# A change to a kernel

A Trainium2 kernel in raw Bass. Each change is traced through the code before it is run; then its result is given, and at the end why.

## The inputs

The reference program's inputs, by name, type and shape:

~~~text
x: float32 [128, 128, 128]
adj: float32 [128, 128, 128]
nodemask: float32 [128, 128]
L0_gnn_W1: float32 [5, 128, 256]
L0_gnn_b1: float32 [5, 256]
L0_gnn_W2: float32 [5, 256, 128]
L0_gnn_b2: float32 [5, 128]
L0_gnn_fusion_w: float32 [5]
L0_ffn_Wg: float32 [8, 128]
L0_ffn_bg: float32 [8]
L0_ffn_W1: float32 [8, 512, 128]
L0_ffn_b1: float32 [8, 512]
L0_ffn_W2: float32 [8, 128, 512]
L0_ffn_b2: float32 [8, 128]
L1_gnn_W: float32 [128, 128]
L1_gnn_b: float32 [128]
L1_ffn_sW1: float32 [128, 128]
L1_ffn_sb1: float32 [128]
L1_ffn_sW2: float32 [128, 128]
L1_ffn_sb2: float32 [128]
L1_ffn_sW3: float32 [128, 128]
L1_ffn_sb3: float32 [128]
L1_ffn_eW1: float32 [4, 128, 128]
L1_ffn_eb1: float32 [4, 128]
L1_ffn_eW2: float32 [4, 128, 64]
L1_ffn_eb2: float32 [4, 64]
L1_ffn_eW3: float32 [4, 64, 128]
L1_ffn_eb3: float32 [4, 128]
L1_ffn_gW: float32 [128, 4]
L1_ffn_gb: float32 [4]
~~~

## The kernel

This version passes the check below. Parts that the changes do not touch are left out, as marked.

~~~python
import numpy as np
import concourse.bass as bass
from concourse import mybir
from contextlib import ExitStack
F32 = mybir.dt.float32
F16 = mybir.dt.float16
F32R = mybir.dt.float32r
I32 = mybir.dt.int32
ALU = mybir.AluOpType
ACT = mybir.ActivationFunctionType
AX = mybir.AxisListType
P = 128
B = 128
N = P
D = P
R = 4
W = R * P
GROUPS = [list(range(25)), [0, 1, 2, 3, 4, 5, 6, 7, 8], [0, 9, 10, 11, 12, 13, 14], [6, 7, 8, 12, 13, 14],
          [3, 4, 5, 9, 10, 11]]
GN = [len(g) for g in GROUPS]
GPT = [P // n for n in GN]
GB = [-(-(-(-B // k)) // R) for k in GPT]
GOFF = [sum(GN[:g]) for g in range(len(GROUPS))]
GR = sum(GN)
NGB = sum(GB)
GHID = 256
E0 = 8
H0 = 512
HC = H0 // P
TILE = 512
NT = (2 * B * N + E0 * (TILE - 1)) // TILE
NTP = NT + NT % 2
NCOL = NTP * R
EW = HC * P + HC * D + HC + 2
E1 = 4
KV = 97
GWID = GHID + 2 * D + 2 + D
BIG = -3.0e38
def consts():
    i = np.arange(P)
    ident = np.eye(P, dtype=np.float32)
# ... lines 42 to 45 left out
    before = (i[:, None] < i[None, :]).astype(np.float32)
# ... lines 47 to 51 left out
        np.broadcast_to(np.arange(P, dtype=np.float32), (P, P)),
# ... lines 53 to 57 left out
        np.broadcast_to(np.arange(P, dtype=np.float32), (P, P)),
# ... lines 59 to 66 left out
CF_W = CF_J + NTP
CH_U, CH_1, CH_I, CH_H = 0, P, 2 * P, 3 * P
CH_W = 3 * P + NCOL
def build(nc, x_tok, x_grp, a_grp, w_grp, fus, wg, bg, w_exp, a_t, w_gcn, b_gcn, mask_t,
          w_s, b_s, e_w1, e_w2, e_w3, b_e, b_out, gw, gb, cf_d, ch_d, sel_d, selp_d, out):
    xln_d = nc.dram_tensor("xln_scratch", (B * N, D), F32, kind="Internal").ap()
    y_d = nc.dram_tensor("expert_rows_scratch", (NTP * TILE, D), F32, kind="Internal").ap()
    c_d = [nc.dram_tensor(f"group_rows_scratch{g}", (GB[g] * R * GPT[g] * GN[g], D), F32, kind="Internal").ap()
           for g in range(len(GROUPS))]
    top = ExitStack()
    with top:
        def alloc(ctx, name, shape, dt=F32):
            return ctx.enter_context(nc.sbuf_tensor(name, shape, dt))
        def bank(ctx, name, shape, dt=F32):
            return ctx.enter_context(nc.psum_tensor(name, shape, dt))
        def sem(name):
            return top.enter_context(nc.semaphore(name))
        def pair(name):
            return [sem(name + "_even"), sem(name + "_odd")]
        def turns(eng, n, body):
            body(0, 0, True, False)
            body(0, 1, True, True)
            with eng.Fori(2, n - 1, 2) as i:
                body(i, 0, True, True)
                body(i, 1, True, True)
            body(n, 0, False, True)
        def turns3(eng, n, body):
            body(0, 0, True, False, False)
            body(0, 1, True, True, False)
            with eng.Fori(2, n - 1, 2) as i:
                body(i, 0, True, True, True)
                body(i, 1, True, True, True)
            body(n, 0, False, True, True)
            body(n, 1, False, False, True)
# ... lines 101 to 104 left out
        ident = cf[:, CF_ID:CF_ID + P]
# ... lines 106 to 112 left out
        with ExitStack() as ctx:
# ... lines 114 to 171 left out
            with nc.Block() as block:
# ... lines 173 to 177 left out
                    def load(j):
                        sp.dma_start(xg[j % 2][:, :, :], x_grp[j]).then_inc(loaded[j % 2], 16)
                        sp.dma_start(ag[j % 2][:, :, :], a_grp[j]).then_inc(loaded[j % 2], 16)
                        sp.dma_start(wj[j % 2][:, :], w_grp[j]).then_inc(loaded[j % 2], 16)
# ... lines 182 to 204 left out
                @block.gpsimd
                def _(pool):
                    nc.gpsimd.memset(mhalf[:, :], -0.5).then_inc(half_set, 1)
                    pool.wait_ge(half_set, 1)
                    with pool.Fori(0, NGB - 1, 2) as i:
                        for p in range(2):
                            pool.wait_ge(pre_ready, i + p + 1)
                            nc.gpsimd.tensor_tensor(root[p][:, :], pre[p][:, :], mhalf[:, :], ALU.pow)\
                              .then_inc(root_done, 1)
# ... lines 214 to 238 left out
                def _(pe):
                    def body(i, p, front, back):
                        j = i + p
                        q = 1 - p
                        if front:
                            pe.wait_ge(a_ready, j + 1)
                            for k in range(R):
                                last = nc.tensor.matmul(p_deg[:, k:k + 1], ag[p][:, k, :], ones[:, :],
# ... lines 247 to 284 left out
                def _(dve):
# ... lines 286 to 302 left out
                    def body(i, p, front, back):
                        j = i + p
                        q = 1 - p
                        if front:
                            dve.wait_ge(loaded[p], 24 * i + 48)
                            nc.vector.tensor_tensor(ag[p][:, :, :], ag[p][:, :, :],
                                                    ident.unsqueeze(1).to_broadcast([P, R, P]), ALU.add)\
                              .then_inc(a_ready, 1)
                            for k in range(R):
                                last = nc.vector.bn_stats(st[p][:, k, :], xg[p][:, k, :])
# ... lines 313 to 366 left out
        with ExitStack() as ctx:
# ... lines 368 to 378 left out
            NB = B // R
# ... lines 380 to 391 left out
            with nc.Block() as block:
                @block.sync
                def _(sp):
                    sp.dma_start(sel[:, :], sel_d).then_inc(c_loaded, 16)
                    sp.dma_start(wgt[:, :], wg).then_inc(c_loaded, 16)
                    def load(j, p):
                        for g in range(len(GROUPS)):
                            src = c_d[g][0:B * GN[g], :].rearrange("(b n) d -> n b d", n=GN[g])
                            sp.dma_start(ct[p][GOFF[g]:GOFF[g] + GN[g], :, :], src[:, bass.ds(R * j, R), :])\
                              .then_inc(loaded[p], 16)
                    def store(j, p):
                        sp.wait_ge(xl_ready, j + 1)
                        sp.dma_start(xln_d.rearrange("(b n) d -> n b d", n=N)[:, bass.ds(R * j, R), :],
                                     xl[p][:, :, :]).then_inc(stored[p], 16)
# ... lines 406 to 414 left out
                    for p in range(2):
                        sp.wait_ge(stored[p], 8 * NB + 1)
                @block.gpsimd
                def _(pool):
                    with pool.Fori(0, NB - 1, 2) as i:
                        for p in range(2):
                            pool.wait_ge(pre_ready, i + p + 1)
                            nc.gpsimd.tensor_tensor(root[p][:, :], pre[p][:, :], mhalf[:, 0:R], ALU.pow)\
                              .then_inc(root_done, 1)
                @block.scalar
                def _(act):
                    def body(i, p, front, back):
                        j = i + p
                        if back:
                            act.wait_ge(t_done, j)
                            nc.scalar.activation(xt[1 - p][:, :], p_t[:, :, :].rearrange("p r d -> p (r d)"), ACT.Copy)\
                              .then_inc(xt_ready, 1)
                    turns(act, NB, body)
                @block.tensor
                def _(pe):
                    def body(i, p, front, back):
# ... lines 436 to 444 left out
                        if back:
                            pe.wait_ge(xl_ready, j)
                            for k in range(R):
                                last = nc.tensor.transpose(p_t[:, k, :], xl[q][:, k, :], ident)
                            last.then_inc(t_done, 1)
                            pe.wait_ge(xt_ready, j)
# ... lines 451 to 454 left out
                    pe.wait_ge(c_loaded, 32)
                    turns(pe, NB, body)
                @block.vector
                def _(dve):
                    dve.sem_inc(stored[0], 1)
                    dve.sem_inc(stored[1], 1)
                    def body(i, p, front, back):
# ... lines 462 to 475 left out
                        if front:
# ... lines 477 to 487 left out
                            nc.vector.tensor_scalar(pre[p][:, :], mv[p][:, :, 1], 1e-5, None, ALU.add)\
                              .then_inc(pre_ready, 1)
                    turns(dve, NB, body)
        with ExitStack() as ctx:
            lg = alloc(ctx, "lg", [P, B, E0])
# ... lines 493 to 539 left out
            with nc.Block() as block:
                @block.sync
                def _(sp):
                    sp.dma_start(bgs[:, :], bg).then_inc(c_loaded, 16)
                @block.gpsimd
                def _(pool):
                    nc.gpsimd.memset(zero[:, :], 0.0).then_inc(zero_set, 1)
                @block.scalar
                def _(act):
                    act.wait_ge(dif_ready, 1)
                    nc.scalar.activation(dif[:, :], dif[:, :], ACT.Exp).then_inc(exp_done, 1)
# ... lines 551 to 582 left out
                def _(dve):
                    count = [0]
                    def step(ins):
                        count[0] += 1
                        ins.then_inc(s, 1)
                        dve.wait_ge(s, count[0])
                    pri = cf[:, CF_PRI:CF_PRI + E0].unsqueeze(1).to_broadcast([P, B, E0])
                    flat = lambda t: t[:, :, :].rearrange("p b e -> p (b e)")
                    dve.wait_ge(c_loaded, 16)
                    h = B // 2
                    nc.vector.tensor_tensor(lg[:, 0:h, :], p_lg[:, 0:h * E0].rearrange("p (b e) -> p b e", e=E0),
                                            bgs[:, :].unsqueeze(1).to_broadcast([P, h, E0]), ALU.add)
                    step(nc.vector.tensor_tensor(lg[:, h:B, :],
                                                 p_lg[:, h * E0:B * E0].rearrange("p (b e) -> p b e", e=E0),
                                                 bgs[:, :].unsqueeze(1).to_broadcast([P, h, E0]), ALU.add))
                    src = lg
                    for k in range(2):
                        step(nc.vector.tensor_reduce(top_s[k][:, :], src[:, :, :], AX.X, ALU.max))
                        step(nc.vector.tensor_tensor(wide[:, :, :], src[:, :, :],
                                                     top_s[k][:, :].unsqueeze(2).to_broadcast([P, B, E0]),
                                                     ALU.is_equal))
                        step(nc.vector.tensor_tensor(wide[:, :, :], wide[:, :, :], pri, ALU.mult))
                        step(nc.vector.tensor_reduce(pm[:, :], wide[:, :, :], AX.X, ALU.max))
                        step(nc.vector.tensor_tensor(mask[k][:, :, :], wide[:, :, :],
                                                     pm[:, :].unsqueeze(2).to_broadcast([P, B, E0]), ALU.is_equal))
                        if k == 0:
                            step(nc.vector.scalar_tensor_tensor(flat(lg), flat(mask[0]), BIG, flat(lg),
# ... lines 610 to 615 left out
                    nc.vector.tensor_copy(tot[:, :], p_tot[:, 0:E0]).then_inc(tot_ready, 1)
                    nc.vector.tensor_tensor(tu[:, :, :], p_tot[:, 0:E0].unsqueeze(2).to_broadcast([P, E0, B]),
                                            ch[:, CH_U:CH_U + P].unsqueeze(1).to_broadcast([P, E0, B]), ALU.mult)\
                      .then_inc(tu_ready, 1)
                    dve.wait_ge(cnt_done, 1)
# ... lines 621 to 623 left out
                    step(nc.vector.tensor_copy(ntl[:, :], cnt_i[:, :]))
                    step(nc.vector.tensor_tensor(b8[:, :, :], ntl[:, :].unsqueeze(1).to_broadcast([P, E0, E0]),
                                                 cf[:, CF_B8:CF_B8 + E0 * E0].rearrange("p (a b) -> p a b", b=E0),
                                                 ALU.mult))
# ... lines 628 to 630 left out
                    step(nc.vector.tensor_tensor(tge[:, :, :],
                                                 cf[:, CF_J:CF_J + NTP].unsqueeze(2).to_broadcast([P, NTP, E0]),
                                                 end[:, :].unsqueeze(1).to_broadcast([P, NTP, E0]), ALU.is_ge))
                    step(nc.vector.tensor_reduce(tex[:, :], tge[:, :, :], AX.X, ALU.add))
                    step(nc.vector.tensor_scalar(texp[:, :], tex[:, :], float(E0 - 1), None, ALU.min))
                    for hb in range(2):
                        dve.wait_ge(rank_done, hb + 1)
                        e = slice(hb * E0 // 2, (hb + 1) * E0 // 2)
                        step(nc.vector.tensor_tensor(posf[:, e, :], p_rank[:, e, :],
                                                     base_r[:, e].unsqueeze(2).to_broadcast([P, E0 // 2, B]), ALU.add))
                    for k in range(2):
                        step(nc.vector.tensor_tensor(wide[:, :, :], mask[k][:, :, :],
# ... lines 643 to 656 left out
                    def one_hots(j, p):
                        for k in range(2):
                            m = 2 * p + k
                            nc.vector.tensor_scalar(lp[m][:, :], iota, lo_f[:, k, bass.ds(j, 1)],
                                                    cf[:, CF_P:CF_P + 1], ALU.is_equal, ALU.mult)
                            nc.vector.tensor_scalar(lt[m][:, :], iota, lo_f[:, k, bass.ds(j, 1)],
                                                    cf[:, bass.ds(j + CF_T, 1)], ALU.is_equal, ALU.mult)
                            last = nc.vector.tensor_scalar(hh[m][:, :], iota_h, hi_f[:, k, bass.ds(j, 1)], None,
                                                           ALU.is_equal)
                        last.then_inc(hot_ready, 1)
# ... lines 667 to 677 left out
        with ExitStack() as ctx:
# ... lines 679 to 686 left out
            p_x = bank(ctx, "p_ex", [P, R, D])
            p_h = [bank(ctx, f"p_eh{c}", [P, W]) for c in range(HC)]
            p_y = [bank(ctx, f"p_ey{p}", [P, W]) for p in range(2)]
            p_yo = bank(ctx, "p_eyo", [P, R, D])
# ... lines 691 to 694 left out
            wc_ready = sem("e_wc_ready")
            gathered = pair("e_gathered")
            idx_ready = sem("e_idx_ready")
            x_done = sem("e_x_done")
# ... lines 699 to 706 left out
            with nc.Block() as block:
                @block.sync
                def _(sp):
                    sp.dma_start(wall[:, :, :], w_exp).then_inc(w_loaded, 16)
                    dst = y_d.rearrange("(t p) d -> p t d", p=P)
                    with sp.Fori(0, NTP - 1, 2) as i:
                        for p in range(2):
                            sp.wait_ge(yo_ready, i + p + 1)
                            sp.dma_start(dst[:, bass.ds((i + p) * R, R), :], yo[p][:, :, :]).then_inc(stored[p], 16)
                    for p in range(2):
                        sp.wait_ge(stored[p], 8 * NTP + 1)
                @block.gpsimd
                def _(pool):
                    def gather(j, p):
                        nc.gpsimd.tensor_copy(idx[p][:, :], ids[:, bass.ds(j * R, R)]).then_inc(idx_ready, 1)
                        pool.wait_ge(idx_ready, j + 1)
                        pool.sem_inc(passed, 1)
                        for k in range(R):
                            pool.indirect_dma_start(
                                out=xg[p][:, k, :], out_offset=None, in_=xln_d,
                                in_offset=bass.IndirectOffsetOnAxis(ap=idx[p][:, k:k + 1], axis=0))\
                                .then_inc(gathered[p], 16)
                    gather(0, 0)
                    gather(1, 1)
                    with pool.Fori(2, NTP - 1, 2) as i:
                        for p in range(2):
                            pool.wait_ge(x_done, i + p - 1)
                            gather(i + p, p)
                @block.scalar
                def _(act):
                    def evacuate(j, p):
                        act.wait_ge(x_done, j + 1)
                        nc.scalar.activation(xt[p][:, :], p_x[:, :, :].rearrange("p r d -> p (r d)"), ACT.Copy)\
                          .then_inc(xt_ready, 1)
                    def hidden(j, p):
                        for c in range(HC):
                            act.wait_ge(h_done, HC * j + c + 1)
                            nc.scalar.activation(ht[p][:, c, :], p_h[c][:, :], ACT.Relu,
                                                 bias=wc[p][:, CB1 + c:CB1 + c + 1]).then_inc(ht_ready, 1)
                    evacuate(0, 0)
# ... lines 747 to 754 left out
                def _(pe):
                    def transpose_x(j, p, half):
                        pe.wait_ge(gathered[p], half * 16 * R + 16 * R)
                        for k in range(R):
                            last = nc.tensor.transpose(p_x[:, k, :], xg[p][:, k, :], ident)
                        last.then_inc(x_done, 1)
                    def up(j, p, c):
                        nc.tensor.matmul(p_h[c][:, :], w1(p, c), xt[p][:, :], start=True, stop=True).then_inc(h_done, 1)
                    def down(j, p, c):
                        pe.wait_ge(ht_ready, HC * j + c + 1)
                        last = nc.tensor.matmul(p_y[p][:, :], w2(p, c), ht[p][:, c, :], start=(c == 0),
                                                stop=(c == HC - 1))
                        if c == HC - 1:
                            last.then_inc(y_done, 1)
                    def transpose_y(j, p):
                        pe.wait_ge(yt_ready, j + 1)
                        for k in range(R):
                            last = nc.tensor.transpose(p_yo[:, k, :], yt[p][:, k * P:(k + 1) * P], ident)
                        last.then_inc(yo_done, 1)
                    def turn(i, p, after, before):
# ... lines 775 to 783 left out
                        if after:
                            if isinstance(i, int):
                                transpose_x(j + 1, 1 - p, (j + 1) // 2)
                            else:
                                pe.wait_ge(gathered[1 - p], (i + 2 * p) * (8 * R) + 16 * R)
                                for k in range(R):
                                    last = nc.tensor.transpose(p_x[:, k, :], xg[1 - p][:, k, :], ident)
                                last.then_inc(x_done, 1)
                        down(j, p, 2)
# ... lines 793 to 808 left out
                    def take(j, p):
                        e = dve.value_load(texp[0:1, bass.ds(j, 1)], min_val=0, max_val=E0 - 1)
                        nc.vector.tensor_copy(wc[p][:, :], wall[:, bass.ds(e, 1), :].rearrange("p a w -> p (a w)"))\
                          .then_inc(wc_ready, 1)
                    def rows(i, p):
                        j = i + p
                        dve.wait_ge(y_done, j + 1)
                        nc.vector.tensor_scalar(yt[p][:, :], p_y[p][:, :], wc[p][:, CB1 + HC:CB1 + HC + 1], None,
                                                ALU.add).then_inc(yt_ready, 1)
                    def turned(i, p):
                        j = i + p
                        dve.wait_ge(yo_done, j + 1)
                        dve.wait_ge(stored[p], 8 * i + 1)
                        nc.vector.tensor_copy(yo[p][:, :, :], p_yo[:, :, :]).then_inc(yo_ready, 1)
# ... lines 823 to 834 left out
        with ExitStack() as ctx:
            NB = B // R
            wgcn = alloc(ctx, "wgcn", [P, D])
            bgcn = alloc(ctx, "bgcn", [P, D])
            maskt = alloc(ctx, "maskt", [P, B])
            ws = alloc(ctx, "ws", [P, 3 * P])
            bs = alloc(ctx, "bs", [P, 2])
            w1 = alloc(ctx, "w1", [P, E1, P])
            w2 = alloc(ctx, "w2", [P, E1, P // 2])
            w3 = alloc(ctx, "w3", [P, 2, D])
            be = alloc(ctx, "be", [P, E1 + 2])
            vraw = alloc(ctx, "vraw", [KV, R, D])
            vout = alloc(ctx, "vout", [KV, R, D], F32R)
# ... lines 848 to 851 left out
            ones = alloc(ctx, "ones_l", [P, 1])
            at = [alloc(ctx, f"at{p}", [P, R, P]) for p in range(2)]
            yg = [alloc(ctx, f"yg{p}", [P, 2, R, D]) for p in range(2)]
            idx = [alloc(ctx, f"idx{p}", [P, 2, R], I32) for p in range(2)]
# ... lines 856 to 866 left out
            gr = alloc(ctx, "gr", [P, R, D])
            hs = [alloc(ctx, f"hs{k}", [P, W]) for k in range(2)]
            he = [alloc(ctx, f"he{e}", [P, W]) for e in range(E1)]
            rp = [alloc(ctx, f"rp{k}", [P, W]) for k in range(2)]
            rc = [alloc(ctx, f"rc{k}", [P, W]) for k in range(2)]
# ... lines 872 to 876 left out
            sv = [alloc(ctx, f"sv{k}", [P, R]) for k in range(8)]
            p_h = [bank(ctx, f"p_lh{k}", [P, W]) for k in range(2)]
            p_t = bank(ctx, "p_lt", [P, R, D])
            p_hl = bank(ctx, "p_hl", [P, R, D])
# ... lines 881 to 884 left out
            LG, CT = 16, P
# ... lines 886 to 889 left out
            cw_s = sem("l_cw_s")
            a_loaded = pair("l_a_loaded")
            gathered = pair("l_gathered")
            idx_ready = sem("l_idx_ready")
            a_ready = sem("l_a_ready")
            x2_ready = sem("l_x2_ready")
            deg_done = sem("l_deg_done")
# ... lines 897 to 902 left out
            weigh = sem("l_weigh_steps")
            sx = sem("l_router_steps")
            xn_ready = [sem(f"l_xn_ready{k}") for k in range(2)]
            t_done = sem("l_t_done")
            x3t_ready = sem("l_x3t_ready")
            x4t_ready = sem("l_x4t_ready")
            hl_done = sem("l_hl_done")
            gg_ready = sem("l_gg_ready")
            ag_done = sem("l_ag_done")
            gr_ready = sem("l_gr_ready")
            lg_done = sem("l_lg_done")
            d_ready = sem("l_d_ready")
            exp_done = sem("l_exp_done")
            cw_ready = sem("l_cw_ready")
            ct_done = sem("l_ct_done")
            cwt_ready = sem("l_cwt_ready")
            cb_done = sem("l_cb_done")
            h_done = sem("l_h_done")
            h_ready = sem("l_h_ready")
            rc_ready = sem("l_rc_ready")
            out_done = sem("l_out_done")
            out_ready = sem("l_out_ready")
            stored = pair("l_stored")
            NC = 13
            with nc.Block() as block:
                @block.sync
                def _(sp):
                    def load(j, p):
                        sp.dma_start(at[p][:, :, :], a_t[:, bass.ds(R * j, R), :]).then_inc(a_loaded[p], 16)
                    def store(j, p):
                        sp.wait_ge(out_ready, j + 2)
                        sp.dma_start(out.rearrange("b n d -> n b d")[:, bass.ds(R * j, R), :], outx[p][:, :, :])\
                          .then_inc(stored[p], 16)
                    load(0, 0)
                    load(1, 1)
                    for dst, src in ((wgcn[:, :], w_gcn), (bgcn[:, :], b_gcn), (maskt[:, :], mask_t),
                                     (ws[:, :], w_s), (bs[:, :], b_s), (w1[:, :, :], e_w1), (w2[:, :, :], e_w2),
                                     (w3[:, :, :], e_w3), (be[:, :], b_e), (vraw[:, :, :], b_out),
                                     (gws[:, :], gw), (gbs[:, :], gb), (selraw[:, :, :, :], selp_d)):
                        sp.dma_start(dst, src).then_inc(c_loaded, 16)
                    sp.wait_ge(ag_done, 1)
                    load(2, 0)
                    with sp.Fori(0, NB - 5, 2) as i:
                        for p in range(2):
                            sp.wait_ge(ag_done, i + p + 2)
                            load(i + p + 3, 1 - p)
                            store(i + p, p)
                    sp.wait_ge(ag_done, NB - 2)
                    load(NB - 1, 1)
                    for j in range(NB - 4, NB):
                        store(j, j % 2)
                    for p in range(2):
                        sp.wait_ge(stored[p], 8 * NB + 1)
                @block.gpsimd
                def _(pool):
                    def gather(j, p):
                        nc.gpsimd.tensor_copy(idx[p][:, :, :], pos_i[:, :, bass.ds(R * j, R)]).then_inc(idx_ready, 1)
                        pool.wait_ge(idx_ready, j + 1)
                        pool.sem_inc(passed, 1)
                        for c in range(2):
                            for k in range(R):
                                pool.indirect_dma_start(
                                    out=yg[p][:, c, k, :], out_offset=None, in_=y_d,
                                    in_offset=bass.IndirectOffsetOnAxis(ap=idx[p][:, c, k:k + 1], axis=0))\
                                    .then_inc(gathered[p], 16)
                    def roots(n, k):
                        pool.wait_ge(pre_ready[k], n)
                        w = (2 - k) * R
                        nc.gpsimd.tensor_tensor(root[k][:, 0:w], pre[k][:, 0:w], mhalf[:, 0:w], ALU.pow)\
                          .then_inc(root_done[k], 1)
                    gather(0, 0)
                    gather(1, 1)
                    roots(1, 0)
                    pool.wait_ge(x2_ready, 2)
                    gather(2, 0)
                    with pool.Fori(1, NB - 4, 2) as i:
                        for p in range(2):
                            j = i + p
                            roots(j, 1)
                            roots(j + 1, 0)
                            pool.wait_ge(x2_ready, 2 * j + 2)
                            gather(j + 2, 1 - p)
                    roots(NB - 3, 1)
                    roots(NB - 2, 0)
                    pool.wait_ge(x2_ready, 2 * (NB - 3) + 2)
                    gather(NB - 1, 1)
                    for j in (NB - 2, NB - 1):
                        roots(j, 1)
                        roots(j + 1, 0)
                    roots(NB, 1)
                @block.scalar
                def _(act):
                    act.sem_inc(stored[0], 1)
                    act.sem_inc(stored[1], 1)
                    act.wait_ge(c_loaded, 16 * NC)
                    act.wait_ge(set_, 2)
                    def relu(c, u, dst, bias):
                        act.wait_ge(h_done, 8 * c + u + 1)
                        nc.scalar.activation(dst, p_h[u % 2][:, :], ACT.Relu, bias=bias).then_inc(h_ready, 1)
                    def normalise(j, k, scale):
                        act.wait_ge(nb_ready[k], j + 1)
                        act.sem_inc(passed, 1)
                        for r in range(R):
                            last = nc.scalar.activation(
                                xn[k][:, r, :], xtok[:, bass.ds(R * j + r, 1), :].rearrange("p a d -> p (a d)"),
                                ACT.Identity, scale=scale[:, r:r + 1], bias=nb[k][:, r:r + 1])
                        last.then_inc(xn_ready[k], 1)
                    def body(i, p, first, middle, back):
                        j = i + p
                        if middle:
                            act.wait_ge(t_done, 2 * j - 1)
                            nc.scalar.activation(x3t[:, :], flat(p_t), ACT.Copy).then_inc(x3t_ready, 1)
                        if back:
                            relu(j - 2, 0, he[0][:, :], be[:, 0:1])
                            act.wait_ge(d_ready, 2 * j - 3)
                            nc.scalar.activation(sm[1][:, :, :], sm[1][:, :, :], ACT.Exp).then_inc(exp_done, 1)
                            relu(j - 2, 1, he[1][:, :], be[:, 1:2])
                            relu(j - 2, 2, he[2][:, :], be[:, 2:3])
                        if middle:
                            act.wait_ge(ag_done, j)
                            for k in range(R):
                                last = nc.scalar.activation(gr[:, k, :], p_ag[:, k, :], ACT.Relu, scale=dm[:, k:k + 1])
                            last.then_inc(gr_ready, 1)
                        if back:
                            act.wait_ge(d_ready, 2 * j - 2)
                            nc.scalar.activation(sv[4][:, :], sv[4][:, :], ACT.Exp).then_inc(exp_done, 1)
                            relu(j - 2, 3, he[3][:, :], be[:, 3:4])
                            relu(j - 2, 4, hs[0][:, :], bs[:, 0:1])
                            relu(j - 2, 5, rp[0][:, :], be[:, E1:E1 + 1])
                            relu(j - 2, 6, rp[1][:, :], be[:, E1 + 1:E1 + 2])
                            act.wait_ge(ct_done, j - 1)
                            nc.scalar.activation(cwt[0:3 * R * E1, :], p_sm[0:3 * R * E1, CT:CT + P], ACT.Copy)\
                              .then_inc(cwt_ready, 1)
                            relu(j - 2, 7, hs[1][:, :], bs[:, 1:2])
                        if middle:
                            normalise(j - 1, 1, root[1])
                            act.wait_ge(t_done, 2 * j)
                            nc.scalar.activation(x4t[:, :], flat(p_t), ACT.Copy).then_inc(x4t_ready, 1)
                        if first:
                            normalise(j, 0, rd)
                    turns3(act, NB, body)
                @block.tensor
                def _(pe):
                    def product(c, u, mms):
                        pe.wait_ge(h_ready, 8 * c + u + 1)
                        for dst, lhs, rhs in mms:
                            last = nc.tensor.matmul(dst, lhs, rhs, start=True, stop=True)
                        last.then_inc(h_done, 1)
                    def spread(dst, pair_):
                        for k in range(R):
                            last = nc.tensor.matmul(dst[:, k, :], selp[:, k, pair_, :], cwt[0:2 * R * E1, :],
                                                    start=True, stop=True)
                        last.then_inc(cb_done, 1)
                    def up(c, e):
                        product(c, e, [(p_h[e % 2][:, :], w1[:, e, :], x4t[:, :])])
                    def second(c, u, pair_):
                        a = 2 * pair_
                        product(c, u, [(p_h[u % 2][0:64, :], w2[:, a, :], he[a][:, :]),
                                       (p_h[u % 2][64:128, :], w2[:, a + 1, :], he[a + 1][:, :])])
                    def body(i, p, first, middle, back):
                        j = i + p
                        c = j - 2
                        q = 1 - p
                        if middle:
                            pe.wait_ge(xn_ready[0], j)
                            for k in range(R):
                                last = nc.tensor.transpose(p_t[:, k, :], xn[0][:, k, :], ident)
                            last.then_inc(t_done, 1)
                        if back:
                            up(c, 0)
                        if middle:
                            pe.wait_ge(x3t_ready, j)
                            for k in range(R):
                                last = nc.tensor.matmul(p_hl[:, k, :], x3t[:, k * P:(k + 1) * P], wgcn[:, :],
                                                        start=True, stop=True)
                            last.then_inc(hl_done, 1)
                        if first:
                            pe.wait_ge(a_ready, j + 1)
                            for k in range(R):
                                last = nc.tensor.matmul(p_sm[:, k:k + 1], at[p][:, k, :], ones[:, :],
                                                        start=True, stop=True)
                            last.then_inc(deg_done, 1)
                        if back:
                            up(c, 1)
                            up(c, 2)
                        if middle:
                            pe.wait_ge(gg_ready, j)
                            for k in range(R):
                                last = nc.tensor.matmul(p_ag[:, k, :], at[q][:, k, :], gg[:, k, :],
                                                        start=True, stop=True)
                            last.then_inc(ag_done, 1)
                        if back:
                            up(c, 3)
                            product(c, 4, [(p_h[0][:, :], ws[:, 0:P], x4t[:, :])])
                        if back:
                            second(c, 5, 0)
                            second(c, 6, 1)
                            pe.wait_ge(cw_ready, j - 1)
                            nc.tensor.transpose(p_sm[:, CT:CT + P],
                                                cws[:, :, :, :].rearrange("p c r e -> p (c r e)").bitcast(F32),
                                                ident).then_inc(ct_done, 1)
                            product(c, 7, [(p_h[1][:, :], ws[:, P:2 * P], hs[0][:, :])])
                            pe.wait_ge(cwt_ready, j - 1)
                            spread(p_cb, 0)
                            spread(p_hl, 1)
                            pe.wait_ge(out_ready, c + 1)
                            nc.tensor.matmul(flat(p_out), cwt[:, :], flat(vout), start=True, stop=False)
                            pe.wait_ge(h_ready, 8 * c + 10)
                            for k in range(R):
                                nc.tensor.matmul(p_out[:, k, :], hs[1][:, k * P:(k + 1) * P], ws[:, 2 * P:3 * P],
                                                 start=False, stop=False)
                        if middle:
                            pe.wait_ge(xn_ready[1], j)
                            for k in range(R):
                                last = nc.tensor.transpose(p_t[:, k, :], xn[1][:, k, :], ident)
                            last.then_inc(t_done, 1)
                        if back:
                            for u in range(2):
                                pe.wait_ge(rc_ready, 2 * c + u + 1)
                                for k in range(R):
# ... lines 1123 to 1132 left out
                    pe.wait_ge(c_loaded, 16 * NC)
                    turns3(pe, NB, body)
                @block.vector
                def _(dve):
                    dve.sem_inc(h_ready, 2)
                    dve.sem_inc(out_ready, 1)
                    nc.vector.memset(ones[:, :], 1.0).then_inc(set_, 1)
                    nc.vector.memset(outx[1][:, 0, :], 1.0)
                    nc.vector.memset(outx[0][:, 0, :], 0.0).then_inc(v_s, 1)
                    dve.wait_ge(v_s, 1)
                    nc.vector.tensor_copy(cwt[:, :], outx[1][0:KV, 0, :])
                    nc.vector.tensor_copy(cws[:, :, :, :].rearrange("p c r e -> p (c r e)"), outx[0][:, 0, :])\
                      .then_inc(set_, 1)
                    dve.wait_ge(c_loaded, 16 * NC)
                    nc.vector.tensor_copy(selp[:, :, :, :], selraw[:, :, :, :])
                    nc.vector.tensor_copy(vout[:, :, :], vraw[:, :, :]).then_inc(v_s, 1)
                    dve.wait_ge(v_s, 2)
                    for a, b in ((32, 64), (96, 97)):
                        hi = vout[a:b, :, :].bitcast(F32)
                        nc.vector.tensor_tensor(vout[a:b, :, :], vraw[a:b, :, :], hi, ALU.subtract)\
                          .then_inc(set_, 1)
                    SX = 17
                    pri = cf[:, CF_PRI + E0 - E1:CF_PRI + E0].unsqueeze(1).to_broadcast([P, R, E1])
                    over = lambda v: v[:, :].unsqueeze(2).to_broadcast([P, R, E1])
                    row = lambda j, r: xtok[:, bass.ds(R * j + r, 1), :].rearrange("p a d -> p (a d)")
                    def largest(src, v):
                        return nc.vector.tensor_reduce(v[:, :], src[:, :, :], AX.X, ALU.max)
                    def same(dst, src, v):
                        return nc.vector.tensor_tensor(dst[:, :, :], src[:, :, :], over(v), ALU.is_equal)
                    def times(dst, src, w):
                        return nc.vector.tensor_tensor(dst[:, :, :], src[:, :, :], w, ALU.mult)
                    def body(i, p, first, middle, back):
                        j = i + p
                        b = j - 1
                        def router(ins):
                            ins.then_inc(sx, 1)
                        def after(n):
                            dve.wait_ge(sx, SX * (j - 2) + n)
                        def choice(c, r):
                            ins = nc.vector.scalar_tensor_tensor(row(j, r), yg[p][:, c, r, :],
                                                                 prob[:, c, bass.ds(R * j + r, 1)], row(j, r),
                                                                 ALU.mult, ALU.add)
                            if r == R - 1:
                                ins.then_inc(x2_ready, 1)
                        def gcn_rows(r):
                            ins = nc.vector.scalar_tensor_tensor(gg[:, r, :], bgcn[:, :],
                                                                 root[0][:, R + r:R + r + 1], p_hl[:, r, :],
                                                                 ALU.mult, ALU.add)
                            if r == R - 1:
                                ins.then_inc(gg_ready, 1)
                        def stats(n, k, r):
                            ins = nc.vector.bn_stats(st[k][:, r, :], row(n, r))
                            if r == R - 1:
                                ins.then_inc(ln[k], 1)
                        if back:
                            dve.wait_ge(lg_done, j - 1)
                            router(nc.vector.tensor_tensor(sm[0][:, :, :],
                                                           p_sm[:, LG:LG + R * E1].rearrange("p (r e) -> p r e", e=E1),
                                                           gbs[:, :].unsqueeze(1).to_broadcast([P, R, E1]), ALU.add))
                        if first:
                            dve.wait_ge(a_loaded[p], 8 * i + 16)
                            nc.vector.tensor_tensor(at[p][:, :, :], at[p][:, :, :],
                                                    ident.unsqueeze(1).to_broadcast([P, R, P]), ALU.add)\
                              .then_inc(a_ready, 1)
                        if back:
                            after(1)
                            router(largest(sm[0], sv[0]))
                        if first:
                            dve.wait_ge(gathered[p], 64 * i + 128)
                            choice(0, 0)
                        if back:
                            after(2)
                            nc.vector.tensor_tensor(sm[1][:, :, :], sm[0][:, :, :], over(sv[0]), ALU.subtract)\
                              .then_inc(d_ready, 1)
                        if first:
                            choice(0, 1)
                            choice(0, 2)
                        if middle:
                            dve.wait_ge(hl_done, j)
                            gcn_rows(0)
                            gcn_rows(1)
                        if back:
                            dve.wait_ge(exp_done, 2 * j - 3)
                            router(nc.vector.tensor_reduce(sv[1][:, :], sm[1][:, :, :], AX.X, ALU.add))
                        if middle:
                            gcn_rows(2)
                        if back:
                            after(3)
                            router(nc.vector.reciprocal(sv[1][:, :], sv[1][:, :]))
                        if middle:
                            gcn_rows(3)
                        if back:
                            after(4)
                            router(times(sm[2], sm[1], over(sv[1])))
                        if first:
                            choice(0, 3)
                        if back:
                            after(5)
                            router(largest(sm[2], sv[2]))
                        if first:
                            dve.wait_ge(deg_done, j + 1)
                            nc.vector.tensor_scalar(pre[0][:, R:2 * R], p_sm[:, 0:R], 1e-8, None, ALU.add)
                            dve.wait_ge(x2_ready, 2 * j + 1)
                            choice(1, 0)
                        if back:
                            after(6)
                            router(same(sm[4], sm[2], sv[2]))
                        if first:
                            choice(1, 1)
                        if back:
                            after(7)
                            router(times(sm[4], sm[4], pri))
                        if first:
                            choice(1, 2)
                        if back:
                            after(8)
                            router(largest(sm[4], sv[7]))
                        if first:
                            choice(1, 3)
                        if back:
                            after(9)
# ... lines 1254 to 1366 left out
                        if back:
                            dve.wait_ge(out_done, j - 1)
                            dve.wait_ge(stored[p], 8 * i - 15)
                            nc.vector.tensor_tensor(outx[p][:, :, :], xtok[:, bass.ds(R * (j - 2), R), :],
                                                    p_out[:, :, :], ALU.add).then_inc(out_ready, 1)
                    turns3(dve, NB, body)
def layout(x, adj, nodemask, L0_gnn_W1, L0_gnn_b1, L0_gnn_W2, L0_gnn_b2, L0_gnn_fusion_w, L0_ffn_Wg, L0_ffn_bg,
           L0_ffn_W1, L0_ffn_b1, L0_ffn_W2, L0_ffn_b2, L1_gnn_W, L1_gnn_b, L1_ffn_sW1, L1_ffn_sb1, L1_ffn_sW2,
# ... lines 1375 to 1400 left out
        np.zeros((P, E0, 1), f)], axis=2)
# ... lines 1402 to 1419 left out
def kernel(**inputs):
    import concourse.bacc as bacc
    from concourse.bass_utils import run_bass_kernel_spmd
    nc = bacc.Bacc("TRN2", target_bir_lowering=False, num_devices=1)
    arrays, args = {}, []
    for name, a in layout(**{k: np.asarray(v) for k, v in inputs.items()}).items():
        arrays["in_" + name] = np.ascontiguousarray(a)
        args.append(nc.dram_tensor("in_" + name, a.shape, mybir.dt.from_np(a.dtype), kind="ExternalInput").ap())
    out = nc.dram_tensor("out_0", (B, N, D), F32, kind="ExternalOutput").ap()
    build(nc, *args, out)
    r = run_bass_kernel_spmd(nc, [arrays], core_ids=[0])
    return r.results[0]["out_0"]
~~~

## The check

Each version is built for the chip and then run in the instruction-level simulator with its race detector on. The run must end, and the outputs must be finite and agree with the reference within bounds. A version can fail by a data race, a semaphore race, a deadlock, NaN or inf, wrong values, a read of memory that it has not written, or a refusal by the build. The simulator fills memory that was never written with NaN and refuses most reads of bytes that still belong to an earlier tile. The race detector takes semaphore waits and drains, with what follows from them, as order. Queue order serves between TensorE's matmuls and transposes, except in the row-tile case below; on another engine it does not order a compute instruction's write after an earlier compute instruction's read, whatever the distance. It also counts as data races, when nothing orders them, two engines on one PSUM bank and 32-partition quadrant, reads included; two matmuls from different row tiles of one tiling mode into one bank and quadrant; and two Pool instructions in which different Q7 cores both read or both write the same 16 partitions, the cores being counted from each operand's start partition. A wait on an engine's compute instruction covers its earlier compute instructions. Most reads of SBUF or PSUM bytes last written under another tensor's name are refused, padding included.

## Change 1, to the kernel above

~~~diff
--- before.py
+++ after.py
@@ -923,6 +923,7 @@
             out_done = sem("l_out_done")
             out_ready = sem("l_out_ready")
             stored = pair("l_stored")
+            SX = 17
             NC = 13
             with nc.Block() as block:
                 @block.sync
@@ -965,27 +966,37 @@
                                     out=yg[p][:, c, k, :], out_offset=None, in_=y_d,
                                     in_offset=bass.IndirectOffsetOnAxis(ap=idx[p][:, c, k:k + 1], axis=0))\
                                     .then_inc(gathered[p], 16)
+                    def plus_one(j, p, n):
+                        pool.wait_ge(a_loaded[p], n)
+                        nc.gpsimd.tensor_tensor(at[p][:, :, :], at[p][:, :, :],
+                                                ident.unsqueeze(1).to_broadcast([P, R, P]), ALU.add)\
+                          .then_inc(a_ready, 1)
                     def roots(n, k):
                         pool.wait_ge(pre_ready[k], n)
                         w = (2 - k) * R
                         nc.gpsimd.tensor_tensor(root[k][:, 0:w], pre[k][:, 0:w], mhalf[:, 0:w], ALU.pow)\
                           .then_inc(root_done[k], 1)
                     gather(0, 0)
+                    plus_one(0, 0, 16)
                     gather(1, 1)
+                    plus_one(1, 1, 16)
                     roots(1, 0)
                     pool.wait_ge(x2_ready, 2)
                     gather(2, 0)
                     with pool.Fori(1, NB - 4, 2) as i:
                         for p in range(2):
                             j = i + p
+                            plus_one(j + 1, p, 8 * i + 24)
                             roots(j, 1)
                             roots(j + 1, 0)
                             pool.wait_ge(x2_ready, 2 * j + 2)
                             gather(j + 2, 1 - p)
+                    plus_one(NB - 2, 0, 8 * NB)
                     roots(NB - 3, 1)
                     roots(NB - 2, 0)
                     pool.wait_ge(x2_ready, 2 * (NB - 3) + 2)
                     gather(NB - 1, 1)
+                    plus_one(NB - 1, 1, 8 * NB)
                     for j in (NB - 2, NB - 1):
                         roots(j, 1)
                         roots(j + 1, 0)
@@ -1024,16 +1035,16 @@
                                 last = nc.scalar.activation(gr[:, k, :], p_ag[:, k, :], ACT.Relu, scale=dm[:, k:k + 1])
                             last.then_inc(gr_ready, 1)
                         if back:
+                            relu(j - 2, 3, he[3][:, :], be[:, 3:4])
                             act.wait_ge(d_ready, 2 * j - 2)
                             nc.scalar.activation(sv[4][:, :], sv[4][:, :], ACT.Exp).then_inc(exp_done, 1)
-                            relu(j - 2, 3, he[3][:, :], be[:, 3:4])
                             relu(j - 2, 4, hs[0][:, :], bs[:, 0:1])
                             relu(j - 2, 5, rp[0][:, :], be[:, E1:E1 + 1])
                             relu(j - 2, 6, rp[1][:, :], be[:, E1 + 1:E1 + 2])
+                            relu(j - 2, 7, hs[1][:, :], bs[:, 1:2])
                             act.wait_ge(ct_done, j - 1)
                             nc.scalar.activation(cwt[0:3 * R * E1, :], p_sm[0:3 * R * E1, CT:CT + P], ACT.Copy)\
                               .then_inc(cwt_ready, 1)
-                            relu(j - 2, 7, hs[1][:, :], bs[:, 1:2])
                         if middle:
                             normalise(j - 1, 1, root[1])
                             act.wait_ge(t_done, 2 * j)
@@ -1077,6 +1088,8 @@
                                                         start=True, stop=True)
                             last.then_inc(hl_done, 1)
                         if first:
+                            if back:
+                                pe.wait_ge(sx, SX * c + 1)
                             pe.wait_ge(a_ready, j + 1)
                             for k in range(R):
                                 last = nc.tensor.matmul(p_sm[:, k:k + 1], at[p][:, k, :], ones[:, :],
@@ -1097,11 +1110,11 @@
                         if back:
                             second(c, 5, 0)
                             second(c, 6, 1)
+                            product(c, 7, [(p_h[1][:, :], ws[:, P:2 * P], hs[0][:, :])])
                             pe.wait_ge(cw_ready, j - 1)
                             nc.tensor.transpose(p_sm[:, CT:CT + P],
                                                 cws[:, :, :, :].rearrange("p c r e -> p (c r e)").bitcast(F32),
                                                 ident).then_inc(ct_done, 1)
-                            product(c, 7, [(p_h[1][:, :], ws[:, P:2 * P], hs[0][:, :])])
                             pe.wait_ge(cwt_ready, j - 1)
                             spread(p_cb, 0)
                             spread(p_hl, 1)
@@ -1151,7 +1164,6 @@
                         hi = vout[a:b, :, :].bitcast(F32)
                         nc.vector.tensor_tensor(vout[a:b, :, :], vraw[a:b, :, :], hi, ALU.subtract)\
                           .then_inc(set_, 1)
-                    SX = 17
                     pri = cf[:, CF_PRI + E0 - E1:CF_PRI + E0].unsqueeze(1).to_broadcast([P, R, E1])
                     over = lambda v: v[:, :].unsqueeze(2).to_broadcast([P, R, E1])
                     row = lambda j, r: xtok[:, bass.ds(R * j + r, 1), :].rearrange("p a d -> p (a d)")
@@ -1190,22 +1202,18 @@
                                                            p_sm[:, LG:LG + R * E1].rearrange("p (r e) -> p r e", e=E1),
                                                            gbs[:, :].unsqueeze(1).to_broadcast([P, R, E1]), ALU.add))
                         if first:
-                            dve.wait_ge(a_loaded[p], 8 * i + 16)
-                            nc.vector.tensor_tensor(at[p][:, :, :], at[p][:, :, :],
-                                                    ident.unsqueeze(1).to_broadcast([P, R, P]), ALU.add)\
-                              .then_inc(a_ready, 1)
+                            dve.wait_ge(gathered[p], 64 * i + 128)
+                            choice(0, 0)
                         if back:
                             after(1)
                             router(largest(sm[0], sv[0]))
                         if first:
-                            dve.wait_ge(gathered[p], 64 * i + 128)
-                            choice(0, 0)
+                            choice(0, 1)
                         if back:
                             after(2)
                             nc.vector.tensor_tensor(sm[1][:, :, :], sm[0][:, :, :], over(sv[0]), ALU.subtract)\
                               .then_inc(d_ready, 1)
                         if first:
-                            choice(0, 1)
                             choice(0, 2)
                         if middle:
                             dve.wait_ge(hl_done, j)
~~~

### Trace

**Step 1. The hunks, in order.**
- H1: `SX = 17` moves to the enclosing scope.
- H2: Pool gains `plus_one`, the in-place add of `ident` on `at[p]`. It waits on `a_loaded[p]` and increments `a_ready`; five call sites.
- H3: ScalarE runs `relu(…,3)` before the `d_ready` wait and `relu(…,7)` before the `ct_done` wait and the `cwt` copy. Touches `p_h[1]`, `he[3]`, `hs[1]`, `h_ready`.
- H4: TensorE waits `sx >= SX*c+1` before the degree matmuls into `p_sm[:, 0:R]`.
- H5: `product(c, 7)` moves before the `cw_ready` wait and the transpose into `p_sm`.
- H6: the inner `SX` goes.
- H7: VectorE loses the add and its `a_loaded` wait. `choice(0,0)` with its `gathered` wait and `choice(0,1)` move earlier.

**Step 2. H1 and H6.** The TensorE `body` and `after` both read `SX` by closure, and it is now defined before the block. The value stays 17.

**Step 3. `plus_one` counts, NB = 32.** Tile t is loaded into slot t%2. Its load is number t//2+1 on that semaphore, so the full value is 16·(t//2+1).
- Tiles 0 and 1 wait for 16, which matches.
- The loop runs i = 1, 3, …, 27, and tile j+1 = i+p+1.
- i=1: p=0 is tile 2 in slot 0, wait 32, needs 32; p=1 is tile 3 in slot 1, wait 32.
- i=13: tiles 14 and 15 wait 128 = 16·8.
- i=27: tiles 28 and 29 wait 240 = 16·15.
- Tail: tiles 30 and 31 wait 256 = 16·16.

All 32 tiles are added in ascending order, so `a_ready >= j+1` on TensorE still names tile j. Can a later load fill the count early? Load t+2 waits `ag_done >= t+1`, which follows the degree matmuls of tile t, which follow `a_ready >= t+1`. Only one load per slot is outstanding.

**Step 4. Operands and accesses of the Pool add.** `at` is SBUF. `ident` is a slice of `cf`, already read by a VectorE `tensor_tensor` beside an SBUF tile. No operand is PSUM, which the Trainium skill (GPSIMD Engine Reference) forbids to this engine. The load of `cf` is left out; it is consumed four blocks earlier.
- The write into `at[p]` follows the DMA by `a_loaded`. That DMA follows TensorE's last read of tile t−2 by `ag_done`.
- TensorE's reads of tile t follow `a_ready`.
- All operands start at partition 0 and span 128, so each core keeps its own 16 partitions. Neighbours `gather` and `roots` touch `pos_i`, `idx`, `y_d`, `yg`, `pre`, `root`, `mhalf`, none of them `at`.
- The previous Pool write to the same slot is ordered through `a_ready`, `ag_done` and `a_loaded`.

**Step 5. Can the Pool order deadlock?** In trip j, `plus_one(j+1)` precedes `roots(j,1)`. It needs load j+1, issued after `ag_done >= j` (`wait_ge(ag_done, i+p+2)` before `load(i+p+3)`).
- `ag_done = j` comes in TensorE body j. It needs `xn_ready[0] >= j`, `a_ready >= j+1` and `gg_ready >= j`.
- These rest on `roots(j,0)`, `plus_one(j)` and `gather(j)`, all issued in trip j−1 or before.
- `roots(j,1)` feeds `normalise(j-1, 1, …)` in ScalarE body j, which comes after `act.wait_ge(ag_done, j)`. TensorE waits on it only at `xn_ready[1] >= j`, after the `p_ag` matmuls.
- SP issues load j+1 after store j−3, which needs `out_ready >= j-1`, produced at the end of VectorE body j−1. That body needs `roots(j-1,1)` and `roots(j,0)`, both in trip j−1.
- Prologue: tiles 0 and 1 need only the unconditional loads. Tile 2 needs `ag_done >= 1`, which rests on `roots(1,0)`, issued earlier.
- Tail: tile 30 precedes `roots(29,1)`, the same pattern. Tile 31 follows `roots(29,1)` and `roots(30,0)` and needs `ag_done >= 30`, which they allow.

No cycle forms in the printed lines.

**Step 6. What the removed VectorE add used to order.** Its `a_ready` increment covered every earlier VectorE instruction before the degree matmuls wrote `p_sm`. The nearest of these is the first router op, which reads `p_sm[:, LG:LG+R*E1]` in the same bank. The Trainium skill (PSUM — Partial Sum Buffer) states that different addresses in one bank and quadrant still collide.
- That op is router increment 1 of body j, by `after(1)`: `SX*(j-2)+1`. With c = j−2 the new wait is the same value: 1 at j=2, 188 at j=13, 494 at j=31.
- For j ≥ 2 the wait therefore covers all of VectorE body j−1 as well, including its read of `p_sm[:, 0:R]`.
- The router op needs `lg_done >= j-1`. Its producer is left out (lines 1123 to 1132, end of TensorE body j−1), so it precedes the new wait in program order.

**Step 7. The same question for j = 1, where `back` is false and no `sx` wait is issued.** TensorE body 1 writes `p_sm[:, 0:R]` again, and VectorE body 0 reads it in `tensor_scalar(pre[0][:, R:2*R], p_sm[:, 0:R], …)`. Is the write ordered after the read?
- Body 1 has `middle` true and waits `xn_ready[0] >= 1`, from `normalise(0,0,rd)` after `nb_ready[0] >= 1`. The producer of `nb_ready` is left out.
- A printed chain exists too. Pool issues `plus_one(1)` before `roots(1,0)`, so `a_ready` gives no cover. But the first VectorE body issues `choice(1,…)` after that read, and `roots(1,0)` consumes `pre[0][:, 0:2R]`, so `pre_ready[0]` follows it.
- The statistics for `normalise(0,0)` are those of rows finished by `choice(1,·)`, so any VectorE increment of `nb_ready[0]` comes later than the read and covers it.

The chain leans on one unprinted line but is forced by the data flow.

**Step 8. H3 and H5 together.** The sequence of `h_done` and `h_ready` increments is still u = 0…7 on both engines.
- `product(c,7)` waits `h_ready >= 8c+8`. With the preset of 2 that is `relu` 5 done, which covers `hs[0]` (u=4) and the last read of `p_h[1]` two steps back. `relu` 6 reads `p_h[0]`, another bank.
- ScalarE's `relu` 7 waits `h_done >= 8c+8`, now raised before the `cw_ready` wait. Both engines were reordered alike, so neither blocks the other.
- `relu` 3 needs `up(c,3)`, which needs `h_ready >= 8c+4` and `gg_ready >= j`. ScalarE has already passed `ag_done >= j`. The second Exp is only delayed behind it.
- `hs[1]` is rewritten by `relu` 7 after `h_done`, and that matmul completes after the previous tile's `hs[1]` matmuls. The Trainium skill (TensorE: Matmul & The Clock Gate) states that matmuls end in program order.
- The `cwt` copy keeps `ct_done`. The next TensorE write to `p_sm` follows `cwt_ready`.

**Step 9. H7 reordering.** `choice(0,0..3)` write distinct rows. The `gathered` wait (128 at i=0, 256 at i=2) still precedes the first. `choice(1,·)` keeps `x2_ready >= 2j+1`. Increment counts of `x2_ready` and `sx` are unchanged.

**Step 10. Weighing.** No fault was found. The riskiest access is the degree matmul into `p_sm` once `a_ready` no longer comes from VectorE. It is closed for j ≥ 2 by `pe.wait_ge(sx, SX * c + 1)` and for j = 1 by `pe.wait_ge(xn_ready[0], j)`. Residual risk lies in a race or cycle through the omitted VectorE lines. The forecast is a pass.

Verdict before the run: it passes the check (chance of passing: 80 in 100).

### Result

The version passed the check.

## Why change 1 passed

A near version failed with a data race:

~~~text
PsumBankConflict: PSUM bank conflict (core 0): PE WRITE(p_sm) and the earlier DVE READ(p_sm) both use PSUM bank 5, partitions 0-31, and nothing orders them: the earlier instruction is DVE instruction #1954 and engine PE is only synchronized with DVE instructions through #1953.
Prior Instruction I-2996 : DVE TensorTensor wait:S[l_lg_done]>=R[DVE_tmp_2993] out=[dt.float32@sm0_set:[[16, 128], [1, 16]]] in=[dt.float32@p_sm_set+16:[[512, 128], [1, 16]], dt.float32@gbs_set:[[4, 128], [0, 4], [1, 4]]] op=AluOpType.add  update:S[l_router_steps]++1
[cut]
~~~

From that version to this one:

~~~diff
--- before.py
+++ after.py
@@ -924,4 +924,5 @@
             out_ready = sem("l_out_ready")
             stored = pair("l_stored")
+            SX = 17
             NC = 13
             with nc.Block() as block:
@@ -1088,4 +1089,6 @@
                             last.then_inc(hl_done, 1)
                         if first:
+                            if back:
+                                pe.wait_ge(sx, SX * c + 1)
                             pe.wait_ge(a_ready, j + 1)
                             for k in range(R):
@@ -1162,5 +1165,4 @@
                         nc.vector.tensor_tensor(vout[a:b, :, :], vraw[a:b, :, :], hi, ALU.subtract)\
                           .then_inc(set_, 1)
-                    SX = 17
                     pri = cf[:, CF_PRI + E0 - E1:CF_PRI + E0].unsqueeze(1).to_broadcast([P, R, E1])
                     over = lambda v: v[:, :].unsqueeze(2).to_broadcast([P, R, E1])
~~~

Moving the add of `ident` to Pool moves the increment of `a_ready` off VectorE. In the kernel before the change, that increment came after the first router op in VectorE's body. So `pe.wait_ge(a_ready, j + 1)` also held the degree matmuls into `p_sm[:, k:k + 1]` behind VectorE's read of `p_sm[:, LG:LG + R * E1]`.

The near version lost that order. Its message names the read: I-2996 waits on `l_lg_done`, reads `p_sm_set+16` and increments `l_router_steps`. The TensorE write into bank 5 is not identified further. It is likely the degree matmul. Its columns 0 to 3 do not overlap the read's columns 16 to 31.

The deciding rule comes from the Trainium skill (PSUM — Partial Sum Buffer), and the message agrees with it. Two engines on one bank and quadrant collide even at different addresses, so they need a semaphore between them.

The added `pe.wait_ge(sx, SX * c + 1)` supplies it. The value names that router op: 1 at j = 2 and 494 at j = 31. `SX = 17` moves outward so that the TensorE body can read it. For j = 0 and j = 1 `back` is false, so no router read exists. The version was not run on a chip.

The trace in hindsight. Step 6 decided it by finding the order lost with VectorE's `a_ready` increment and matching the new wait to the router read; 1, 188 and 494 recount correctly.

Step 5's "That body needs `roots(j-1,1)` and `roots(j,0)`, both in trip j−1" gives no lines for the need, but it fits the printed ones. The loop issues both calls in trip j−1. TensorE body j−1 waits for `xn_ready[1] >= j-1`, which comes from `normalise(j-2, 1, root[1])` and so from `roots(j-1,1)`. The `hl_done >= j` wait in VectorE body j rests on `normalise(j-1, 0, rd)`, and no earlier printed line of that body increments `nb_ready[0]`, so the part resting on `roots(j,0)` falls in body j−1. The lines that increment `out_done` and `nb_ready` are left out.

Steps 4 (load of `cf`), 5, 6 (`lg_done`) and 7 (`nb_ready`, `pre_ready`) rested on left-out lines. The pass settles, for the simulator, the doubts about a cycle and about j = 1.

To carry over. When an instruction that increments a semaphore moves to another engine, list what its old position also ordered for the waiter, including reads of other columns of a PSUM bank the waiter writes. Check that a new wait names that read by count on the first and last trips.
